# A change to a kernel

A Trainium2 kernel in raw Bass. Each change is traced through the code before it is run; then its result is given, and at the end why.

## The inputs

From the reference program:

~~~python
kernel_name = 'mk_decoder_postln_d4_seqx_r4_c4b520'
~~~

The reference program's inputs, by name, type and shape:

~~~text
x: float32 [8, 256, 256]
ctx_1024: float32 [8, 77, 256]
L0_attn_qkv_w: float32 [256, 768]
L0_attn_qkv_b: float32 [768]
L0_attn_w1_write: float32 [256, 64]
L0_attn_w2_write: float32 [256, 64]
L0_attn_w1_read: float32 [256, 64]
L0_attn_w2_read: float32 [256, 64]
L0_attn_kv_geo_w: float32 [256, 512]
L0_attn_out_w: float32 [256, 256]
L0_attn_out_b: float32 [256]
L0_attn_kv_gate: float32 []
L0_attn_mem_scale: float32 [16]
L0_attn_decay_logits: float32 [16]
L0_xattn_ln1_w: float32 [256]
L0_xattn_ln1_b: float32 [256]
L0_xattn_ln2_w: float32 [256]
L0_xattn_ln2_b: float32 [256]
L0_xattn_Wq: float32 [256, 1024]
L0_xattn_Wkv: float32 [256, 2048]
L0_xattn_Wo: float32 [1024, 256]
L0_ffn_router_w: float32 [256, 8]
L0_ffn_w1: float32 [8, 256, 256]
L0_ffn_w2: float32 [8, 256, 256]
L0_ffn_shared_gate_up: float32 [256, 512]
L0_ffn_shared_down: float32 [256, 256]
L0_ffn_shared_gate_w: float32 [256, 1]
L1_attn_Wq: float32 [256, 256]
L1_attn_bq: float32 [256]
L1_attn_Wk: float32 [256, 256]
L1_attn_bk: float32 [256]
L1_attn_Wv: float32 [256, 256]
L1_attn_bv: float32 [256]
L1_xattn_ln1_g: float32 [256]
L1_xattn_ln1_b: float32 [256]
L1_xattn_ln2_g: float32 [256]
L1_xattn_ln2_b: float32 [256]
L1_xattn_Wq: float32 [256, 1024]
L1_xattn_Wkv: float32 [256, 2048]
L1_xattn_Wo: float32 [1024, 256]
L1_ffn_expert_sel: float32 [16, 256]
L1_ffn_keys: float32 [16, 256, 64]
L1_ffn_values: float32 [16, 64, 256]
L1_ffn_route_scale: float32 [1]
L2_attn_Wq_w: float32 [256, 256]
L2_attn_Wq_b: float32 [256]
L2_attn_Wk_w: float32 [256, 256]
L2_attn_Wk_b: float32 [256]
L2_attn_Wv_w: float32 [256, 256]
L2_attn_Wv_b: float32 [256]
L2_attn_Wo_w: float32 [256, 256]
L2_attn_Wo_b: float32 [256]
L2_xattn_Wq: float32 [256, 256]
L2_xattn_bq: float32 [256]
L2_xattn_Wk: float32 [256, 256]
L2_xattn_bk: float32 [256]
L2_xattn_Wv: float32 [256, 256]
L2_xattn_bv: float32 [256]
L2_xattn_Wp: float32 [256, 256]
L2_xattn_bp: float32 [256]
L2_ffn_rhs: float32 [256, 256]
L3_attn_W_in: float32 [1024, 256]
L3_attn_b_in: float32 [1024]
L3_attn_W_gate: float32 [512, 256]
L3_attn_b_gate: float32 [512]
L3_attn_W_out: float32 [256, 512]
L3_attn_b_out: float32 [256]
L3_attn_A_log: float32 [512, 16]
L3_attn_B_mat: float32 [512, 16]
L3_attn_C_mat: float32 [512, 16]
L3_attn_D_vec: float32 [512]
L3_xattn_Wq: float32 [256, 256]
L3_xattn_bq: float32 [256]
L3_xattn_Wk: float32 [256, 256]
L3_xattn_bk: float32 [256]
L3_xattn_Wv: float32 [256, 256]
L3_xattn_bv: float32 [256]
L3_xattn_Wo: float32 [256, 256]
L3_xattn_bo: float32 [256]
L3_ffn_gate_w: float32 [256, 8]
L3_ffn_w1: float32 [8, 256, 1024]
L3_ffn_w2: float32 [8, 1024, 256]
~~~

## The kernel

This version passes the check below. Parts that the changes do not touch are left out, as marked.

~~~python
from collections import namedtuple
from contextlib import ExitStack
import numpy as np
import concourse.bass as bass
from concourse import mybir
F32 = mybir.dt.float32
BF16 = mybir.dt.bfloat16
I32 = mybir.dt.int32
U32 = mybir.dt.uint32
ALU = mybir.AluOpType
ACT = mybir.ActivationFunctionType
AX = mybir.AxisListType
P = 128
B = 8
T = 256
D = 256
C = D // P
TT = T // P
# ... lines 19 to 23 left out
CTX = 77
EPS = 1e-5
MASKED = -1e30
BANK = 512
W_COLS = 9984
DH16 = D // H
HB = 64
# ... lines 31 to 46 left out
    at, out = 0, {}
# ... lines 48 to 51 left out
CONST = columns([("ident", 128), ("causal", 128), ("causal_t", 128), ("block", 128), ("tri", 128), ("ones", 128),
# ... lines 53 to 58 left out
SCAN = columns([("wx", C * P), ("wd", C * P), ("wg", C * P), ("bx", 1), ("bd", 1), ("bg", 1), ("a_log", 16),
# ... lines 60 to 76 left out
def part(image, table, name, chunks=None):
    at, n = table[name]
    v = image[:, at:at + n]
    return v.rearrange("p (c n) -> p c n", c=chunks) if chunks else v
def tail_dve(nc, S, dve, meanwhile=None):
    for tt in range(TT):
        nc.vector.bn_stats(S.bst[:, tt, :], S.ysb[:, tt, :])
    dve.drain()
    for tt in range(TT):
        last = nc.vector.bn_aggr(S.mv[:, tt, :], S.bst[:, tt, :])
# ... lines 87 to 93 left out
    for tt in range(TT):
        last = nc.vector.tensor_scalar(S.yn[:, tt, :], S.ysb[:, tt, :], S.mv[:, tt, 0:1], S.rstd[:, tt:tt + 1],
                                       ALU.subtract, ALU.mult)
# ... lines 97 to 105 left out
def tail_pool(nc, S, pool, b):
# ... lines 107 to 109 left out
    nc.gpsimd.tensor_copy(S.x_nat[:, bass.ds(b * TT, TT), :], S.yn[:]).then_inc(S.yn_free, 1)
# ... lines 111 to 114 left out
        for tt in range(TT):
# ... lines 116 to 118 left out
def tail_act(nc, S, act, slot, b):
# ... lines 120 to 122 left out
    nc.scalar.activation(S.x_t[:, :, bass.ds(b * T, T)],
                         S.O[:, slot, :].rearrange("p (c t) -> p c t", c=C), ACT.Copy).then_inc(S.o_free[slot], 1)
def pool_residual(nc, S, pool, b, bias=None):
    pool.wait_ge(S.xres_free, 1)
    pool.sem_inc(S.xres_free, -1)
    x = S.x_nat[:, bass.ds(b * TT, TT), :]
    if bias is None:
        nc.gpsimd.tensor_copy(S.xres[:], x).then_inc(S.xres_ready, 1)
    else:
        for tt in range(TT):
            last = nc.gpsimd.tensor_tensor(S.xres[:, tt, :], S.x_nat[:, bass.ds(b * TT + tt, 1), :].rearrange("p a d -> p (a d)"), bias, ALU.add)
        last.then_inc(S.xres_ready, 1)
def dve_output(nc, S, dve, slot, meanwhile=None):
    dve.wait_ge(S.y_full, 1)
    dve.sem_inc(S.y_full, -1)
    dve.wait_ge(S.xres_ready, 1)
    dve.sem_inc(S.xres_ready, -1)
    nc.vector.tensor_tensor(S.ysb[:], S.O[:, slot, :].rearrange("p (t d) -> p t d", t=TT), S.xres[:], ALU.add)\
        .then_inc(S.o_free[slot], 1)
    dve.drain().then_inc(S.xres_free, 1)
    tail_dve(nc, S, dve, meanwhile)
def sync_x(nc, S, sp, b):
    sp.wait_ge(S.xc_free, 1)
    sp.sem_inc(S.xc_free, -1)
    sp.dma_start(S.xc[:, :, 1:1 + T], S.x_t[:, :, bass.ds(b * T, T)]).then_inc(S.xc_ready, 16)
def prefetch(nc, S, sp, k):
    if k < len(PACK):
        n = sum(w for _, w in PACK[k].values())
        sp.dma_start(S.arena[k % 2][:, 0:n], S.packs[k]).then_inc(S.weights_ready[k], 16)
Marks = namedtuple("Marks", "setup pads v_sb v_full k_full k_sb k_dma q_full q_sb q_dma s_full max_done neg_full neg_sb "
                            "neg_dma st_full exp_done pv_full attn_ready y_full yn_ready yt_full xt_done ln_stat "
# ... lines 154 to 160 stand in the diff
def cross16(nc, S, k, scale):
    W, TB, M = S.arena[k % 2], PACK[k], S.marks
    used = sum(n for _, n in TB.values())
    NK = B * CTX
    with ExitStack() as ctx:
        def sb(name, shape, dt=F32):
            return ctx.enter_context(nc.sbuf_tensor(f"{name}_{k}", shape, dt))
        v2 = W[:, used:used + B * H * 32].rearrange("p (b h m) -> p b h m", b=B, h=H)
        k_pad = W[:, used + B * H * 32:used + B * H * 32 + 4 * NK].rearrange("p (c n) -> p c n", c=4)
        prob_t = sb("prob_t", [P, C, 4, 2, T])
# ... lines 171 to 180 left out
        def bank(j):
            return S.R[:, j // 2, j % 2 * BANK:(j % 2 + 1) * BANK]
# ... lines 183 to 205 left out
        def _(pe):
# ... lines 207 to 231 left out
            def scores(b, qt):
                if qt == 0:
# ... lines 234 to 238 left out
                    else:
                        pe.wait_ge(M.exp_done, 2 * (b - 1))
# ... lines 241 to 254 left out
            def scores_t(b, t):
                if t == 0:
# ... lines 257 to 259 left out
                    else:
                        pe.wait_ge(M.exp_done, 2 * b)
                else:
                    pe.wait_ge(M.exp_done, 2 * b + 1)
# ... lines 264 to 269 left out
            def product(b, t):
                pe.wait_ge(M.exp_done, 2 * b + t + 1)
# ... lines 272 to 284 left out
                if t == 1:
                    last.then_inc(M.pv_full, 1)
            def output(b):
                pe.wait_ge(M.attn_ready, b + 1)
                if b >= 1:
                    pe.wait_ge(M.xt_done, b)
                for tt in range(TT):
                    for t in range(C):
                        last = nc.tensor.matmul(S_y[:, tt * D:(tt + 1) * D], attn_t[:, b % 2, t, tt * P:(tt + 1) * P], wo[:, t, :],
                                                start=(t == 0), stop=(t == C - 1))
                last.then_inc(M.y_full, 1)
            def transposed(b):
                pe.wait_ge(M.yn_ready, b + 1)
                for c in range(C):
                    for tt in range(TT):
                        last = nc.tensor.transpose(S_y[:, (c * TT + tt) * P:(c * TT + tt + 1) * P],
                                                   S.x_nat[:, b * TT + tt, c * P:(c + 1) * P], S.ident)
                last.then_inc(M.yt_full, 1)
# ... lines 303 to 339 left out
        def _(act):
            bk = part(W, TB, "bk")
            def queries(b):
                act.wait_ge(M.q_full, b + 1)
                for t in range(C):
                    last = nc.scalar.activation(q_pad[:, b % 3, 2 * t, :], S_q[:, t * T:(t + 1) * T], ACT.Identity,
                                                bias=bq_s[:, t:t + 1], scale=scale)
# ... lines 347 to 354 left out
            def transposed(b):
                act.wait_ge(M.yt_full, b + 1)
                nc.scalar.activation(S.x_t[:, :, b * T:(b + 1) * T], S_y.rearrange("p (c t) -> p c t", c=C), ACT.Copy)\
                    .then_inc(M.xt_done, 1)
# ... lines 359 to 382 left out
        def _(dve):
# ... lines 384 to 396 left out
            def residual(b):
                dve.wait_ge(M.y_full, b + 1)
                dve.wait_ge(M.xres_ready, b + 1)
                nc.vector.tensor_tensor(S.ysb[:], S_y.rearrange("p (t d) -> p t d", t=TT), xres[:, b % 2, :, :], ALU.add)
                dve.drain()
                for tt in range(TT):
                    nc.vector.bn_stats(S.bst[:, tt, :], S.ysb[:, tt, :])
                dve.drain()
                for tt in range(TT):
                    last = nc.vector.bn_aggr(S.mv[:, tt, :], S.bst[:, tt, :])
                last.then_inc(M.ln_stat, 1)
            def normalised(b):
                dve.wait_ge(M.rstd_ready, b + 1)
                for tt in range(TT):
                    last = nc.vector.tensor_scalar(S.x_nat[:, b * TT + tt, :], S.ysb[:, tt, :], S.mv[:, tt, 0:1],
                                                   S.rstd[:, tt:tt + 1], ALU.subtract, ALU.mult)
                last.then_inc(M.yn_ready, 1)
# ... lines 414 to 420 left out
            for pair in range(B // 2):
                dve.wait_ge(M.v_full, pair + 1)
                for s in range(2):
                    heads = S.O[0:CTX, pair % 2, :].rearrange("p (b g m) -> p b g m", b=2, m=32)[:, :, :, 16 * s:16 * s + 16]
                    bias = bv[0:CTX, :].rearrange("p (g m) -> p g m", m=32)[:, :, 16 * s:16 * s + 16]
# ... lines 426 to 446 left out
        def _(pool):
            bo = part(W, TB, "bo")
            def residual(b):
                for tt in range(TT):
                    last = nc.gpsimd.tensor_tensor(xres[:, b % 2, tt, :], S.x_nat[:, b * TT + tt, :], bo, ALU.add)
                last.then_inc(M.xres_ready, 1)
# ... lines 453 to 465 left out
def causal16(nc, S, k, scale):
    W, TB, M = S.arena[k % 2], PACK[k], S.marks
    used = sum(n for _, n in TB.values())
    with ExitStack() as ctx:
        def sb(name, shape, dt=F32):
            return ctx.enter_context(nc.sbuf_tensor(f"{name}_{k}", shape, dt))
# ... lines 472 to 513 left out
        def _(pe):
# ... lines 515 to 540 left out
            def scores(b, f):
# ... lines 542 to 559 left out
                for j in range(4):
                    last = nc.tensor.matmul(bank(j).rearrange("p (m n) -> p m n", m=m)[:, :, n - P:n], S.ident_b,
                                            causal.unsqueeze(1).to_broadcast([P, m, P]), start=False, stop=True,
                                            skip_group_check=True)
# ... lines 564 to 573 left out
            def scores_t(b, f):
# ... lines 575 to 582 left out
                for i, c in enumerate(range(4) if f == 2 else (2 * f, 2 * f + 1)):
                    for j in range(4):
                        nc.tensor.matmul(bank(j)[:, i * n:(i + 1) * n], k_pad[32 * j:32 * j + 17, b % 3, c, kt * P:(kt + 1) * P],
                                         q_pad[32 * j:32 * j + 17, b % 3, c, kt * P:T], start=(i == 0), stop=False,
                                         skip_group_check=True)
                m = BANK // n
                for j in range(4):
                    last = nc.tensor.matmul(bank(j).rearrange("p (m n) -> p m n", m=m)[:, :, 0:P], S.ident_b,
                                            causal_t.unsqueeze(1).to_broadcast([P, m, P]), start=False, stop=True,
                                            skip_group_check=True)
# ... lines 593 to 624 left out
            def transposed(b):
                pe.wait_ge(M.yn_ready, b + 1)
                if b + 4 < B:
                    pe.wait_ge(M.v_sb, b + 5)
                for c in range(C):
                    for tt in range(TT):
                        last = nc.tensor.transpose(S_y[:, (c * TT + tt) * P:(c * TT + tt + 1) * P],
                                                   S.x_nat[:, b * TT + tt, c * P:(c + 1) * P], S.ident)
                last.then_inc(M.yt_full, 1)
# ... lines 634 to 711 left out
            def transposed(b):
                act.wait_ge(M.yt_full, b + 1)
                nc.scalar.activation(S.x_t[:, :, b * T:(b + 1) * T], S_y.rearrange("p (c t) -> p c t", c=C), ACT.Copy)\
                    .then_inc(M.xt_done, 1)
# ... lines 716 to 777 left out
            def normalised(b):
                dve.wait_ge(M.rstd_ready, b + 1)
                for tt in range(TT):
                    last = nc.vector.tensor_scalar(S.x_nat[:, b * TT + tt, :], S.ysb[:, tt, :], S.mv[:, tt, 0:1],
                                                   S.rstd[:, tt:tt + 1], ALU.subtract, ALU.mult)
                last.then_inc(M.yn_ready, 1)
# ... lines 784 to 812 left out
            def residual(b):
                for tt in range(TT):
                    last = nc.gpsimd.tensor_tensor(xres[:, b % 2, tt, :], S.x_nat[:, b * TT + tt, :], bo, ALU.add)
                last.then_inc(M.xres_ready, 1)
# ... lines 817 to 831 left out
    W, TB, M = S.arena[k % 2], PACK[k], S.marks
    used = sum(n for _, n in TB.values())
    with ExitStack() as ctx:
        def sb(name, shape, dt=F32):
            return ctx.enter_context(nc.sbuf_tensor(f"{name}_{k}", shape, dt))
# ... lines 837 to 1052 left out
            def transposed(b):
                act.wait_ge(M.yt_full, b + 1)
                nc.scalar.activation(S.x_t[:, :, b * T:(b + 1) * T], S_y.rearrange("p (c t) -> p c t", c=C), ACT.Copy)\
                    .then_inc(M.xt_done, 1)
# ... lines 1057 to 1116 left out
            def normalised(b):
                dve.wait_ge(M.rstd_ready, b + 1)
                for tt in range(TT):
                    last = nc.vector.tensor_scalar(S.x_nat[:, b * TT + tt, :], S.ysb[:, tt, :], S.mv[:, tt, 0:1],
                                                   S.rstd[:, tt:tt + 1], ALU.subtract, ALU.mult)
                last.then_inc(M.yn_ready, 1)
# ... lines 1123 to 1159 left out
    W, TB, M = S.arena[k % 2], PACK[k], S.marks
    spare = S.arena[(k + 1) % 2]
    used = sum(n for _, n in TB.values())
# ... lines 1163 to 1165 left out
        at = [(i, name) for i in range(-AHEAD, B + 4) for name, of in jobs.items() if 0 <= i + of < B]
# ... lines 1167 to 1171 left out
        def sb(name, shape, dt=F32):
            return ctx.enter_context(nc.sbuf_tensor(f"{name}_{k}", shape, dt))
# ... lines 1174 to 1187 left out
        state = scratch(RT * T).rearrange("p (j t) -> p j t", j=RT)
# ... lines 1189 to 1393 left out
            def output(b):
                pe.wait_ge(M.attn_ready, b + 1)
                mixed_free(b + 3, "out")
                for tt in range(TT):
                    for t in range(C):
                        last = nc.tensor.matmul(S_y[:, tt * D:(tt + 1) * D], attn_t[:, b % 2, t, tt * P:(tt + 1) * P], wo[:, t, :],
                                                start=(t == 0), stop=(t == C - 1))
                last.then_inc(M.yd_full, 1)
            def transposed(b):
                pe.wait_ge(M.yn_ready, b + 1)
                mixed_free(b + 4, "tail")
                for c in range(C):
                    for tt in range(TT):
                        last = nc.tensor.transpose(S_y[:, (c * TT + tt) * P:(c * TT + tt + 1) * P],
                                                   S.x_nat[:, b * TT + tt, c * P:(c + 1) * P], S.ident)
                last.then_inc(M.ya_full, 1)
# ... lines 1410 to 1515 left out
            def transposed(b):
                mixed_full()
                nc.scalar.activation(S.x_t[:, :, b * T:(b + 1) * T], S_y.rearrange("p (c t) -> p c t", c=C), ACT.Copy)\
                    .then_inc(M.yb_done, 1)
# ... lines 1520 to 1629 left out
            def normalised(b):
                dve.wait_ge(M.rstd_ready, b + 1)
                for tt in range(TT):
                    last = nc.vector.tensor_scalar(S.x_nat[:, b * TT + tt, :], S.ysb[:, tt, :], S.mv[:, tt, 0:1],
                                                   S.rstd[:, tt:tt + 1], ALU.subtract, ALU.mult)
                last.then_inc(M.yn_ready, 1)
# ... lines 1636 to 1686 left out
            def residual(b):
                for tt in range(TT):
                    last = nc.gpsimd.tensor_tensor(xres[:, b % 2, tt, :], S.x_nat[:, b * TT + tt, :], bo, ALU.add)
                last.then_inc(M.xres_ready, 1)
# ... lines 1691 to 1722 left out
    W, TB, M = S.arena[k % 2], PACK[k], S.marks
    spare = S.arena[(k + 1) % 2]
    used = sum(n for _, n in TB.values())
# ... lines 1726 to 1741 left out
        at = PERCEIVER_JOBS.index(name)
        return job_at[b, at // 3, at % 3] + 1
    with ExitStack() as ctx:
        def sb(name, shape, dt=F32):
            return ctx.enter_context(nc.sbuf_tensor(f"{name}_{k}", shape, dt))
        q_t = [spare[:, 0:HP * T].rearrange("p (h t) -> p h t", h=HP), sb("q_t", [P, HP, T])[:]]
        at = HP * T
# ... lines 1749 to 1771 left out
        S_o, S_x = S.O[:, 0, :], S.O[:, 1, :]
# ... lines 1773 to 2038 left out
            def normalised(b):
                dve.wait_ge(M.rstd_ready, b + 1)
                for tt in range(TT):
                    last = nc.vector.tensor_scalar(S.x_nat[:, b * TT + tt, :], S.ysb[:, tt, :], S.mv[:, tt, 0:1],
                                                   S.rstd[:, tt:tt + 1], ALU.subtract, ALU.mult)
                last.then_inc(M.yn_ready, 1)
# ... lines 2045 to 2141 left out
    for tt in range(B * TT):
# ... lines 2143 to 2148 left out
    for tt in range(NT):
        nc.vector.max(top[:, tt, :], prob[:, tt, :])
    dve.drain()
    for tt in range(NT):
# ... lines 2153 to 2168 left out
def moe_silu(nc, S, k):
    W, TB = S.arena[k % 2], PACK[k]
    E, FC, NT = 8, 2, B * TT
    with ExitStack() as ctx:
        def sb(name, shape, dt=F32):
            return ctx.enter_context(nc.sbuf_tensor(f"{name}_{k}", shape, dt))
# ... lines 2175 to 2177 left out
        top = sb("top", [P, NT, 8])
# ... lines 2179 to 2191 left out
        def _(pe):
# ... lines 2193 to 2205 left out
            def outputs(src, w, slot):
# ... lines 2207 to 2332 left out
def moe_relu(nc, S, k):
    W, TB = S.arena[k % 2], PACK[k]
    E, EH, CHOSEN, NT = 16, 64, 4, B * TT
    HC = E * EH // P
    with ExitStack() as ctx:
        def sb(name, shape, dt=F32):
            return ctx.enter_context(nc.sbuf_tensor(f"{name}_{k}", shape, dt))
        prob = sb("prob", [P, NT, E])
        top = sb("top", [P, NT, 8])
# ... lines 2342 to 2357 left out
        def _(pe):
# ... lines 2359 to 2372 left out
            def outputs():
# ... lines 2374 to 2423 left out
        def _(dve):
# ... lines 2425 to 2447 left out
            with dve.Fori(0, B) as b:
# ... lines 2449 to 2458 left out
                dve.wait_ge(S.y_full, 1)
                dve.sem_inc(S.y_full, -1)
# ... lines 2461 to 2468 left out
def int8_product(nc, S, k):
    W, TB = S.arena[k % 2], PACK[k]
    with ExitStack() as ctx:
        def sb(name, shape, dt=F32):
            return ctx.enter_context(nc.sbuf_tensor(f"{name}_{k}", shape, dt))
# ... lines 2474 to 2488 left out
        def _(pe):
# ... lines 2490 to 2502 left out
            def product():
# ... lines 2504 to 2517 left out
                last.then_inc(S.y_full, 1)
# ... lines 2519 to 2528 left out
        def _(act):
            act.wait_ge(S.at_full, 1)
            act.sem_inc(S.at_full, -1)
            nc.scalar.activation(rhs_q[:].rearrange("p c n -> p (c n)"), S.O[:, 0, :], ACT.Copy).then_inc(S.o_free[0], 1)
            act.wait_ge(S.at_full, 1)
            act.sem_inc(S.at_full, -1)
            nc.scalar.activation(rhs_scale[:], S.O[:, 1, 0:D], ACT.Copy).then_inc(S.o_free[1], 1)
            act.drain().then_inc(S.setup_act, 1)
            def rows():
                act.wait_ge(S.at_full, 1)
                act.sem_inc(S.at_full, -1)
                nc.scalar.activation(lhs_q[:].rearrange("p c t -> p (c t)"), S.O[:, 0, :], ACT.Copy).then_inc(S.o_free[0], 1)
# ... lines 2541 to 2546 left out
        def _(dve):
            def quantise(out, x, scale, inv):
# ... lines 2549 to 2552 left out
                nc.vector.reciprocal(inv[:], scale[:])
# ... lines 2554 to 2560 left out
            def rows(b):
                quantise(lhs_i, S.x_nat[:, bass.ds(b * TT, TT), :], row_scale, row_inv).then_inc(S.q_full, 1)
            def output(b, meanwhile=None):
                dve.wait_ge(S.y_full, 1)
                dve.sem_inc(S.y_full, -1)
                for tt in range(TT):
                    last = nc.vector.scalar_tensor_tensor(S.ysb[:, tt, :], S.O[:, 0, tt * D:(tt + 1) * D], row_scale[:, tt:tt + 1],
# ... lines 2568 to 2570 left out
                nc.vector.tensor_tensor(S.ysb[:], S.ysb[:], S.x_nat[:, bass.ds(b * TT, TT), :], ALU.add)
# ... lines 2572 to 2575 left out
            for nb in range(C):
                nc.vector.tensor_copy(col_wide[:, nb, :], col_scale[:, nb:nb + 1].to_broadcast([P, P]))
            dve.drain().then_inc(S.setup_dve, 1)
            dve.wait_ge(S.setup_act, 1)
            dve.sem_inc(S.setup_act, -1)
            rows(0)
            with dve.Fori(0, B - 1) as b:
                output(b, lambda: rows(b + 1))
            output(B - 1)
        @block.gpsimd
# ... lines 2586 to 2640 stand in the diff
            prefetch(nc, S, sp, k + 1)
# ... lines 2642 to 2847 stand in the diff
                dve.drain()
                for tt in range(TT):
                    last = nc.vector.bn_aggr(S.mv[:, tt, :], S.bst[:, tt, :])
                last.then_inc(M.ln_stat, 1)
            def normalised(b):
                dve.wait_ge(M.rstd_ready, b + 1)
                for tt in range(TT):
# ... lines 2855 to 2896 stand in the diff
        def _(pool):
            for b in range(B):
                pool.wait_ge(M.ln_stat, b + 1)
                nc.gpsimd.tensor_scalar(S.rstd[:], S.mv[:, :, 1], EPS, None, ALU.add)
                pool.drain()
                nc.gpsimd.tensor_tensor(S.rstd[:], S.rstd[:], part(S.const, CONST, "neg_half")[:, 0:TT], ALU.pow)\
                    .then_inc(M.rstd_ready, 1)
            settle(pool, M.ln_stat, B)
def moe_capacity(nc, S, k, out):
    W, TB = S.arena[k % 2], PACK[k]
# ... lines 2907 to 2913 left out
    with ExitStack() as ctx:
        def sb(name, shape, dt=F32):
            return ctx.enter_context(nc.sbuf_tensor(f"{name}_{k}", shape, dt))
        prob = sb("prob", [P, NT, E3])
        total = sb("total", [P, NT])
        top = sb("top", [P, NT, 8])
# ... lines 2920 to 2931 left out
        to = sb("to", [P, NT], U32)
        back = sb("back", [P, NT], U32)
        gates = sb("gates", [P, NT])
# ... lines 2935 to 2946 left out
        def _(sp):
# ... lines 2948 to 2950 left out
            def rows(e, s):
# ... lines 2952 to 2980 left out
        def _(pe):
            gate = part(W, TB, "gate", C)
            tri, ones = part(S.const, CONST, "tri"), part(S.const, CONST, "ones")
# ... lines 2984 to 3009 left out
            def expert(s, last_one=False):
# ... lines 3011 to 3038 left out
                for t, n in ROWS:
# ... lines 3040 to 3042 left out
                    if t == 1:
                        last.then_inc(S.y_full, 1)
# ... lines 3045 to 3052 left out
        def _(act):
            act.wait_ge(S.max_ready, 1)
            act.sem_inc(S.max_ready, -1)
            nc.scalar.activation(prob[:], prob[:], ACT.Exp).then_inc(S.p_ready, 1)
# ... lines 3057 to 3217 left out
def decoder(nc, dram, layers=range(12)):
    with ExitStack() as ctx:
        S = Shared()
        def sb(name, shape, dt=F32):
            return ctx.enter_context(nc.sbuf_tensor(name, shape, dt))
# ... lines 3223 to 3226 left out
        S.max_ready = sem("max_ready")
        S.p_ready = sem("p_ready")
        S.o_full = sem("o_full")
        S.q_full = sem("q_full")
        S.v_full = sem("v_full")
        S.v_full_act = sem("v_full_act")
        S.h_full = sem("h_full")
        S.h_full_up = sem("h_full_up")
        S.y_full = sem("y_full")
        S.at_full = sem("at_full")
        S.yt_full = sem("yt_full")
        S.ln_stat = sem("ln_stat")
        S.ln_rstd = sem("ln_rstd")
        S.yn_ready_pe = sem("yn_ready_pe")
        S.yn_ready_pool = sem("yn_ready_pool")
        S.yn_free = sem("yn_free")
        S.x_ready = sem("x_ready")
        S.xres_ready = sem("xres_ready")
        S.xres_free = sem("xres_free")
        S.xc_ready = sem("xc_ready")
        S.xc_free = sem("xc_free")
        S.setup_act = sem("setup_act")
        S.setup_dve = sem("setup_dve")
        S.hid_free = sem("hid_free")
        S.h_ready = sem("h_ready")
        S.sg_ready = sem("sg_ready")
        S.sh_ready = sem("sh_ready")
        S.zeros_ready = sem("zeros_ready")
        S.slots_clear = sem("slots_clear")
        S.to_ready = sem("to_ready")
        S.scattered = sem("scattered")
        S.dispatched = sem("dispatched")
        S.combined = sem("combined")
        S.gathered = sems("gathered", 4)
        S.ye_free = sem("ye_free")
        S.ye_ready = sem("ye_ready")
        S.out_stored = sem("out_stored")
        S.r_free = sems("r_free")
        S.t_free = sems("t_free")
        S.o_free = sems("o_free")
        S.ew_ready = sems("ew_ready")
        S.ew_free = sems("ew_free")
        S.xe_ready = sems("xe_ready")
        S.xe_free = sems("xe_free")
        S.ye_stored = sems("ye_stored")
        S.weights_ready = sems("weights_ready", len(PACK))
        S.marks = Marks(*[sem(f"a_{name}") for name in Marks._fields])
        loaded = ctx.enter_context(nc.semaphore("loaded"))
        set_up = ctx.enter_context(nc.semaphore("set_up"))
        S.x_nat = sb("x_nat", [P, B * TT, D])
        S.x_pad = sb("x_t", [P, C, N + 1])
        S.x_t = S.x_pad[:, :, 0:N]
        S.ctx_t = sb("ctx_t", [P, C, B * CTX])
        S.const = sb("const", [P, sum(n for _, n in CONST.values())])
        S.masks = sb("masks", [P, 3, P], BF16)
        ident_b = sb("ident_b", [P, P], BF16)
        S.arena = [sb(f"arena{i}", [P, W_COLS]) for i in range(2)]
        S.xc = sb("xc", [P, C, 1 + T])
        S.xres = sb("xres", [P, TT, D])
        S.ysb = sb("ysb", [P, TT, D])
        S.yn = sb("yn", [P, TT, D])
        S.bst = sb("bst", [P, TT, 6])
        S.mv = sb("mv", [P, TT, 2])
        S.rstd = sb("rstd", [P, TT])
        S.ident = part(S.const, CONST, "ident")
        S.ident_b = ident_b[:]
        S.R = ctx.enter_context(nc.psum_tensor("R", [P, 2, 2 * BANK], F32))
        S.T = ctx.enter_context(nc.psum_tensor("T", [P, 2, BANK], F32))
        S.O = ctx.enter_context(nc.psum_tensor("O", [P, 2, BANK], F32))
        S.packs = [dram[f"pack{i}"] for i in range(len(PACK))]
        S.ctx_dram, S.w1_dram, S.w2_dram = dram["ctx"], dram["w1"], dram["w2"]
        S.xe_dram = nc.dram_tensor("slots_in", (E3 * CAP + N, D), F32, kind="Internal").ap()
        S.ye_dram = nc.dram_tensor("slots_out", (E3 * CAP + 1, D), F32, kind="Internal").ap()
# ... lines 3300 to 3376 left out
    win, wg = np.asarray(i[s + "W_in"]), np.asarray(i[s + "W_gate"])
    b_in, bg = np.asarray(i[s + "b_in"]), np.asarray(i[s + "b_gate"])
    DI = wg.shape[0]
    col = lambda v: np.asarray(v).reshape(-1, 1)
    scan = []
# ... lines 3382 to 3412 left out
    const = cat(np.eye(P), np.where(j <= p, 0, MASKED), np.where(p <= j, 0, MASKED), np.where(p // 64 == j // 64, 0, MASKED),
                (p <= j) * 1.0, np.ones((P, P)), np.maximum(steps, 0), (steps > 0) * 1.0, rep(np.arange(16)),
                np.full((P, 16), -0.5), np.full((P, 64), 0.5), p * 1.0,
                (p // DH16 == np.arange(HT)) * 1.0, (p // LW == np.arange(H)) * 1.0, even * 1.0, ~even * 1.0, sel)
# ... lines 3417 to 3431 left out
~~~

## The check

Each version is built for the chip and then run in the instruction-level simulator with its race detector on. The run must end, and the outputs must be finite and agree with the reference within bounds. A version can fail by a data race, a semaphore race, a deadlock, NaN or inf, wrong values, a read of memory that it has not written, or a refusal by the build. The simulator fills memory that was never written with NaN and refuses most reads of bytes that still belong to an earlier tile.

## Change 1, to the kernel above

~~~diff
--- before.py
+++ after.py
@@ -154,7 +154,7 @@
                             "rstd_ready xres_ready y_read c_in c_stat c_rstd cn_ready cnt_sb first_done x_done xa_full "
                             "xd_full t_full pt_dve pt_act o_full rec_ready rows_ready recb_sb lat_stat lat_rstd lat_ready spare_free qb_done yb_done qa_full qd_full ya_full "
                             "yd_full feat_ready kg_ready line_ready lam_exp "
-                            "setup_bc g_done prod_done state_done state_used diag_done odd_full odd_sb")
+                            "setup_bc g_done prod_done state_done state_used diag_done odd_full odd_sb d_done")
 def settle(engine, mark, total):
     engine.wait_ge(mark, total)
     engine.sem_inc(mark, -total)
@@ -2586,55 +2586,42 @@
         def _(pool):
             with pool.Fori(0, B) as b:
                 tail_pool(nc, S, pool, b)
-SCAN_GROUPS = ((0, BANK), (BANK, 2 * BANK), (3 * BANK, BANK))
 def selective_scan(nc, S, k):
     W, TB, M = S.arena[k % 2], PACK[k], S.marks
     spare = S.arena[(k + 1) % 2]
     used = sum(n for _, n in TB.values())
-    CT, NS, DEEP, HELD, WIDE = 4, 16, 3, 6, 2 * BANK
-    UNITS = [(g, ct) for g in range(len(SCAN_GROUPS)) for ct in range(CT)]
-    STEPS = len(UNITS) * NS
+    CT, NS, DEEP, HELD, PAIR = 4, 16, 6, 10, 2
+    UNITS = B // PAIR * CT
+    STEPS = UNITS * NS
     with ExitStack() as ctx:
         def sb(name, shape, dt=F32):
             return ctx.enter_context(nc.sbuf_tensor(f"{name}_{k}", shape, dt))
-        decay = W[:, used:used + DEEP * WIDE].rearrange("p (s n) -> p s n", s=DEEP)
-        u = W[:, used + DEEP * WIDE:used + (DEEP + 2) * WIDE].rearrange("p (s n) -> p s n", s=2)
-        top = W_COLS - HELD * WIDE
+        decay = W[:, used:used + DEEP * BANK].rearrange("p (s n) -> p s n", s=DEEP)
+        top = W_COLS - HELD * BANK
         state = spare[:, top:W_COLS].rearrange("p (s n) -> p s n", s=HELD)
-        xp = sb("xp", [P, 2, WIDE])
-        odd = sb("odd", [P, WIDE])
-        delta = sb("delta", [P, 2, WIDE])
-        gated = sb("gated", [P, 2, CT, WIDE])
+        delta = sb("delta", [P, 2, BANK])
+        xp = sb("xp", [P, 2, BANK])
+        u = sb("u", [P, 2, BANK])
+        gated = sb("gated", [P, 3, BANK])
+        odd = sb("odd", [P, BANK])
         neg_a = sb("neg_a", [P, CT, NS])
         bc = sb("bc", [P, CT, NS])
+        half_bg = sb("half_bg", [P, CT, 1])
         diag = sb("diag", [P, CT, NS, HB])
         skip = sb("skip", [P, CT, P])
-        ysb = sb("ysb_own", [P, 2, TT, D])
         swap = sb("swap", [P, P])
         halves = sb("halves", [P, HB])
+        ysb = sb("ysb_own", [P, 2, TT, D])
         scan = part(W, TB, "scan", CT)
+        S_d, S_x = S.T[:, 0, :], S.T[:, 1, :]
         def of(name, ct):
             at, n = SCAN[name]
             return scan[:, ct, at:at + n]
-        def matrix(name, ct):
-            return of(name, ct).rearrange("p (c n) -> p c n", c=C)
-        def width(i):
-            return SCAN_GROUPS[UNITS[i][0]][1]
-        def batches(g):
-            at, n = SCAN_GROUPS[g]
-            return range(at // T, (at + n) // T)
-        def step_of(b):
-            for g in range(len(SCAN_GROUPS)):
-                if b in batches(g):
-                    return (g + 1) * CT * NS + 3 + 4 * (b - batches(g)[0])
-        def out_bank(b):
-            return S.T[:, 0, :] if b == B - 1 else S.O[:, 0, :]
-        def turn_bank(b):
-            return S.T[:, 1, :] if b == B - 1 else S.O[:, 1, :]
-        def job_psum(i, name):
-            n = width(i)
-            at = BANK if n == BANK and name == "x" else 0
-            return S.T[:].rearrange("p a n -> p (a n)")[:, at:at + n]
+        def all_of(name):
+            at, n = SCAN[name]
+            return scan[:, :, at:at + n]
+        def sums(i, a):
+            return S.R[:, i % 2, a * BANK:(a + 1) * BANK]
         block = ctx.enter_context(nc.Block())
         @block.sync
         def _(sp):
@@ -2642,206 +2629,196 @@
         @block.tensor
         def _(pe):
             wout = part(W, TB, "wout", CT)
-            jobs = [0]
-            def project(i, name):
-                g, ct = UNITS[i]
-                first, n = SCAN_GROUPS[g]
-                if name == "x" and n == BANK:
-                    if jobs[0] > 1:
-                        pe.wait_ge(M.qb_done, jobs[0] - 1)
-                elif jobs[0]:
-                    pe.wait_ge(M.qb_done, jobs[0])
-                w, psum = matrix("w" + name, ct), job_psum(i, name)
-                for ch in range(n // BANK):
-                    for c in range(C):
-                        last = nc.tensor.matmul(psum[:, ch * BANK:(ch + 1) * BANK], w[:, c, :],
-                                                S.x_t[:, c, first + ch * BANK:first + (ch + 1) * BANK],
-                                                start=(c == 0), stop=(c == C - 1))
-                last.then_inc(M.qa_full, 1)
-                jobs[0] += 1
+            def project(i, name, psum, full):
+                g, ct = i // CT, i % CT
+                w = of(name, ct).rearrange("p (c n) -> p c n", c=C)
+                for c in range(C):
+                    last = nc.tensor.matmul(psum, w[:, c, :], S.x_t[:, c, g * BANK:(g + 1) * BANK], start=(c == 0), stop=(c == C - 1))
+                last.then_inc(full, 1)
+            def deltas(i):
+                if i >= 1:
+                    pe.wait_ge(M.g_done, i)
+                project(i, "wd", S_d, M.qa_full)
+            def gates(i):
+                pe.wait_ge(M.d_done, i + 1)
+                project(i, "wg", S_d, M.qa_full)
+            def inputs(i):
+                if i >= 1:
+                    pe.wait_ge(M.x_done, i)
+                project(i, "wx", S_x, M.qd_full)
             def skipped(i):
-                g, ct = UNITS[i]
-                if i >= 1:
-                    pe.wait_ge(M.prod_done, i)
+                if i >= 2:
+                    pe.wait_ge(M.prod_done, i - 1)
                 pe.wait_ge(M.x_done, i + 1)
-                for ch in range(width(i) // BANK):
-                    nc.tensor.matmul(S.R[:, 0, ch * BANK:(ch + 1) * BANK], skip[:, ct, :],
-                                     xp[:, i % 2, ch * BANK:(ch + 1) * BANK], start=True, stop=False, skip_group_check=True)
+                nc.tensor.matmul(sums(i, 0), skip[:, i % CT, :], xp[:, i % 2, :], start=True, stop=False, skip_group_check=True)
             def summed(i, n):
-                g, ct = UNITS[i]
                 q = i * NS + n
                 if n == 0 and 0 < i < CT:
                     pe.wait_ge(M.diag_done, i)
                 pe.wait_ge(M.state_done, q + 2)
-                for ch in range(width(i) // BANK):
-                    cols = slice(ch * BANK, (ch + 1) * BANK)
-                    for a in range(2):
-                        for h in range(2):
-                            rows, to = slice(h * HB, (h + 1) * HB), (h + a) % 2 * HB
-                            last = nc.tensor.matmul(S.R[to:to + HB, a, cols], diag[rows, ct, n + a, :],
-                                                    state[rows, (q + a) % HELD, cols], start=(a == 1 and n == 0),
-                                                    stop=False, skip_group_check=True)
+                for a in range(2):
+                    for h in range(2):
+                        rows, to = slice(h * HB, (h + 1) * HB), (h + a) % 2 * HB
+                        last = nc.tensor.matmul(sums(i, a)[to:to + HB, :], diag[rows, i % CT, n + a, :], state[rows, (q + a) % HELD, :],
+                                                start=(a == 1 and n == 0), stop=False, skip_group_check=True)
                 last.then_inc(M.state_used, 2)
             def swapped(i):
                 pe.wait_ge(M.odd_sb, i + 1)
-                for ch in range(width(i) // BANK):
-                    cols = slice(ch * BANK, (ch + 1) * BANK)
-                    last = nc.tensor.matmul(S.R[:, 0, cols], swap[:], odd[:, cols], start=False, stop=True, skip_group_check=True)
-                last.then_inc(M.pv_full, 1)
-            def output(b):
-                g = 0 if b in batches(0) else 1 if b in batches(1) else 2
-                at = (b - batches(g)[0]) * T
-                if b == batches(g)[0]:
-                    pe.wait_ge(M.prod_done, CT * (g + 1))
-                if b >= 1:
-                    pe.wait_ge(M.y_read, b if b < B - 1 else b - 1)
-                for tt in range(TT):
-                    y = out_bank(b)[:, tt * D:(tt + 1) * D]
-                    for c in range(CT):
-                        nc.tensor.matmul(y, gated[:, g % 2, c, at + tt * P:at + (tt + 1) * P], wout[:, c, :],
-                                         start=(c == 0), stop=False)
-                    last = nc.tensor.matmul(y, part(S.const, CONST, "ones")[0:1, :], part(W, TB, "bo")[0:1, :],
-                                            start=False, stop=True)
-                last.then_inc(M.y_full, 1)
+                nc.tensor.matmul(sums(i, 0), swap[:], odd[:], start=False, stop=True, skip_group_check=True).then_inc(M.pv_full, 1)
+            def output(i):
+                g, ct = i // CT, i % CT
+                if ct == 0:
+                    if g >= 1:
+                        pe.wait_ge(M.xt_done, PAIR * g)
+                    for s in range(PAIR):
+                        for tt in range(TT):
+                            nc.tensor.matmul(S.O[:, s, tt * D:(tt + 1) * D], part(S.const, CONST, "ones")[0:1, :],
+                                             part(W, TB, "bo")[0:1, :], start=(tt == 0), stop=False, skip_group_check=True)
+                pe.wait_ge(M.prod_done, i + 1)
+                for s in range(PAIR):
+                    for tt in range(TT):
+                        at = s * T + tt * P
+                        last = nc.tensor.matmul(S.O[:, s, tt * D:(tt + 1) * D], gated[:, i % 3, at:at + P], wout[:, ct, :],
+                                                start=False, stop=(ct == CT - 1), skip_group_check=True)
+                    if ct == CT - 1:
+                        last.then_inc(M.y_full, 1)
             def transposed(b):
                 pe.wait_ge(M.yn_ready, b + 1)
-                if 1 <= b < B - 1:
-                    pe.wait_ge(M.xt_done, b)
                 for c in range(C):
                     for tt in range(TT):
-                        last = nc.tensor.transpose(turn_bank(b)[:, (c * TT + tt) * P:(c * TT + tt + 1) * P],
+                        last = nc.tensor.transpose(S.O[:, b % PAIR, (c * TT + tt) * P:(c * TT + tt + 1) * P],
                                                    S.x_nat[:, b * TT + tt, c * P:(c + 1) * P], S.ident)
                 last.then_inc(M.yt_full, 1)
-            outputs = {step_of(b): b for b in range(B - 2)}
-            turns = {step_of(b) + 8: b for b in range(B - 2)}
             pe.wait_ge(S.weights_ready[k], 16)
-            for name in "dxg":
-                project(0, name)
+            deltas(0)
+            inputs(0)
+            gates(0)
             pe.wait_ge(M.setup, 1)
-            for i in range(len(UNITS)):
+            for i in range(UNITS):
+                g, ct = i // CT, i % CT
                 skipped(i)
                 for n in range(0, NS, 2):
                     summed(i, n)
-                    q = i * NS + n + 1
-                    if i + 1 < len(UNITS) and n in (0, 2, 6):
-                        project(i + 1, {0: "d", 2: "x", 6: "g"}[n])
-                    if q in outputs:
-                        output(outputs[q])
-                    if q in turns:
-                        transposed(turns[q])
+                    if n == 0:
+                        if g >= 1 and ct == 1:
+                            transposed(PAIR * g - 1)
+                        if i + 1 < UNITS:
+                            deltas(i + 1)
+                    if n == 2:
+                        if i >= 1:
+                            swapped(i - 1)
+                        if i + 1 < UNITS:
+                            inputs(i + 1)
+                    if n == 6 and i + 1 < UNITS:
+                        gates(i + 1)
+                    if n == 8 and i >= 1:
+                        output(i - 1)
+                    if n == 14 and g >= 1 and ct == 0:
+                        transposed(PAIR * g - 2)
                 pe.drain().then_inc(M.odd_full, 1)
-                swapped(i)
-            output(B - 2)
-            output(B - 1)
+            swapped(UNITS - 1)
+            output(UNITS - 1)
             transposed(B - 2)
             transposed(B - 1)
             settle(pe, M.setup, 1)
-            settle(pe, M.qb_done, jobs[0])
-            settle(pe, M.x_done, len(UNITS))
+            settle(pe, M.d_done, UNITS)
+            settle(pe, M.g_done, UNITS)
+            settle(pe, M.x_done, UNITS)
             settle(pe, M.diag_done, CT - 1)
             settle(pe, M.state_done, STEPS)
-            settle(pe, M.odd_sb, len(UNITS))
-            settle(pe, M.prod_done, len(UNITS))
-            settle(pe, M.y_read, B)
+            settle(pe, M.odd_sb, UNITS)
+            settle(pe, M.prod_done, UNITS)
             settle(pe, M.yn_ready, B)
             settle(pe, M.xt_done, B)
         @block.scalar
         def _(act):
-            jobs = [0]
-            def evacuated(i, name, dst, func):
-                g, ct = UNITS[i]
-                jobs[0] += 1
-                act.wait_ge(M.qa_full, jobs[0])
-                nc.scalar.activation(dst, job_psum(i, name), func, bias=of("b" + name, ct)).then_inc(M.qb_done, 1)
             def deltas(i):
-                evacuated(i, "d", delta[:, i % 2, 0:width(i)], ACT.Relu)
+                act.wait_ge(M.qa_full, 2 * i + 1)
+                nc.scalar.activation(delta[:, i % 2, :], S_d, ACT.Relu, bias=of("bd", i % CT)).then_inc(M.d_done, 1)
             def inputs(i):
-                evacuated(i, "x", xp[:, i % 2, 0:width(i)], ACT.Identity)
-                act.drain().then_inc(M.x_done, 1)
+                act.wait_ge(M.qd_full, i + 1)
+                nc.scalar.activation(xp[:, i % 2, :], S_x, ACT.Identity, bias=of("bx", i % CT)).then_inc(M.x_done, 1)
             def gates(i):
-                g, ct = UNITS[i]
-                evacuated(i, "g", gated[:, g % 2, ct, 0:width(i)], ACT.Sigmoid)
-                act.drain().then_inc(M.g_done, 1)
+                act.wait_ge(M.qa_full, 2 * i + 2)
+                nc.scalar.activation(gated[:, i % 3, :], S_d, ACT.Tanh, bias=half_bg[:, i % CT, :], scale=0.5).then_inc(M.g_done, 1)
             def decays(i, n):
-                g, ct = UNITS[i]
                 q = i * NS + n
                 if q >= DEEP:
                     act.wait_ge(M.state_done, q - DEEP + 1)
-                nb = width(i) // T
-                nc.scalar.activation(decay[:, q % DEEP, 0:width(i)].rearrange("p (b t) -> p b t", b=nb)[:, :, 1:T],
-                                     delta[:, i % 2, 0:width(i)].rearrange("p (b t) -> p b t", b=nb)[:, :, 1:T], ACT.Exp,
-                                     scale=neg_a[:, ct, n:n + 1]).then_inc(M.exp_done, 1)
+                nc.scalar.activation(decay[:, q % DEEP, :].rearrange("p (b t) -> p b t", b=PAIR)[:, :, 1:T],
+                                     delta[:, i % 2, :].rearrange("p (b t) -> p b t", b=PAIR)[:, :, 1:T], ACT.Exp,
+                                     scale=neg_a[:, i % CT, n:n + 1]).then_inc(M.exp_done, 1)
             def diagonal(ct, n):
                 last = nc.scalar.activation(diag[:, ct, n, :], halves[:], ACT.Identity, scale=bc[:, ct, n:n + 1])
                 if n == NS - 1:
                     last.then_inc(M.diag_done, 1)
             def odd_part(i):
                 act.wait_ge(M.odd_full, i + 1)
-                nc.scalar.activation(odd[:, 0:width(i)], S.R[:, 1, 0:width(i)], ACT.Copy).then_inc(M.odd_sb, 1)
+                nc.scalar.activation(odd[:], sums(i, 1), ACT.Copy).then_inc(M.odd_sb, 1)
             def transposed(b):
                 act.wait_ge(M.yt_full, b + 1)
-                nc.scalar.activation(S.x_t[:, :, b * T:(b + 1) * T], turn_bank(b).rearrange("p (c t) -> p c t", c=C), ACT.Copy)\
+                nc.scalar.activation(S.x_t[:, :, b * T:(b + 1) * T], S.O[:, b % PAIR, :].rearrange("p (c t) -> p c t", c=C), ACT.Copy)\
                     .then_inc(M.xt_done, 1)
-            turns = {step_of(b) + 12: b for b in range(B - 2)}
             act.wait_ge(S.weights_ready[k], 16)
-            at, _ = SCAN["a_log"]
-            nc.scalar.activation(neg_a[:], scan[:, :, at:at + NS], ACT.Exp)
+            nc.scalar.activation(neg_a[:], all_of("a_log"), ACT.Exp)
             act.drain()
             nc.scalar.activation(neg_a[:], neg_a[:], ACT.Copy, scale=-1.0)
             deltas(0)
             inputs(0)
+            act.drain()
             act.wait_ge(M.setup_bc, 1)
-            for i in range(len(UNITS)):
-                g, ct = UNITS[i]
+            for i in range(UNITS):
+                g, ct = i // CT, i % CT
                 for n in range(NS):
                     decays(i, n)
-                    q = i * NS + n
-                    if i == 0 and n == 3:
+                    if i == 0 and n == 4:
                         gates(0)
-                    if i >= 1 and n == 3:
-                        odd_part(i - 1)
-                    if i + 1 < len(UNITS):
+                    if i + 1 < CT:
+                        diagonal(i + 1, n)
+                    if n == 6:
+                        if i >= 1:
+                            odd_part(i - 1)
+                        if g >= 1 and ct == 1:
+                            transposed(PAIR * g - 2)
+                    if n == 8 and g >= 1 and ct == 1:
+                        transposed(PAIR * g - 1)
+                    if i + 1 < UNITS:
                         if n == 9:
                             deltas(i + 1)
-                        if n == 10:
+                        if n == 11:
                             inputs(i + 1)
-                        if n == 13:
+                        if n == 14:
                             gates(i + 1)
-                    if i + 1 < CT:
-                        diagonal(i + 1, n)
-                    if q in turns:
-                        transposed(turns[q])
-            odd_part(len(UNITS) - 1)
+            odd_part(UNITS - 1)
             transposed(B - 2)
             transposed(B - 1)
             settle(act, M.setup_bc, 1)
-            settle(act, M.qa_full, jobs[0])
-            settle(act, M.odd_full, len(UNITS))
+            settle(act, M.qa_full, 2 * UNITS)
+            settle(act, M.qd_full, UNITS)
+            settle(act, M.odd_full, UNITS)
             settle(act, M.yt_full, B)
         @block.vector
         def _(dve):
             def weighted(i):
-                n = width(i)
-                dve.wait_ge(M.qb_done, 3 * i + 2)
-                nc.vector.tensor_tensor(u[:, i % 2, 0:n], xp[:, i % 2, 0:n], delta[:, i % 2, 0:n], ALU.mult)
+                dve.wait_ge(M.d_done, i + 1)
+                dve.wait_ge(M.x_done, i + 1)
+                nc.vector.tensor_tensor(u[:, i % 2, :], xp[:, i % 2, :], delta[:, i % 2, :], ALU.mult)
             def scanned(i, n):
                 q = i * NS + n
                 dve.wait_ge(M.exp_done, q + 1)
                 if q >= HELD:
                     dve.wait_ge(M.state_used, q - HELD + 1)
-                nc.vector.tensor_tensor_scan(state[:, q % HELD, 0:width(i)], decay[:, q % DEEP, 0:width(i)],
-                                             u[:, i % 2, 0:width(i)], 0.0, ALU.mult, ALU.add).then_inc(M.state_done, 1)
+                nc.vector.tensor_tensor_scan(state[:, q % HELD, :], decay[:, q % DEEP, :], u[:, i % 2, :], 0.0, ALU.mult, ALU.add)\
+                    .then_inc(M.state_done, 1)
             def product(i):
-                g, ct = UNITS[i]
-                n = width(i)
                 dve.wait_ge(M.pv_full, i + 1)
                 dve.wait_ge(M.g_done, i + 1)
-                nc.vector.tensor_tensor(gated[:, g % 2, ct, 0:n], gated[:, g % 2, ct, 0:n], S.R[:, 0, 0:n], ALU.mult)\
+                nc.vector.scalar_tensor_tensor(gated[:, i % 3, :], gated[:, i % 3, :], 1.0, sums(i, 0), ALU.add, ALU.mult)\
                     .then_inc(M.prod_done, 1)
             def residual(b):
                 dve.wait_ge(M.y_full, b + 1)
-                nc.vector.tensor_tensor(ysb[:, b % 2, :, :], out_bank(b).rearrange("p (t d) -> p t d", t=TT),
-                                        S.x_nat[:, b * TT:(b + 1) * TT, :], ALU.add).then_inc(M.y_read, 1)
+                nc.vector.tensor_tensor(ysb[:, b % 2, :, :], S.O[:, b % PAIR, :].rearrange("p (t d) -> p t d", t=TT),
+                                        S.x_nat[:, b * TT:(b + 1) * TT, :], ALU.add)
                 dve.drain()
                 for tt in range(TT):
                     nc.vector.bn_stats(S.bst[:, tt, :], ysb[:, b % 2, tt, :])
@@ -2855,42 +2832,43 @@
                     last = nc.vector.tensor_scalar(S.x_nat[:, b * TT + tt, :], ysb[:, b % 2, tt, :], S.mv[:, tt, 0:1],
                                                    S.rstd[:, tt:tt + 1], ALU.subtract, ALU.mult)
                 last.then_inc(M.yn_ready, 1)
-            outputs = {step_of(b) + 5: b for b in range(B - 2)}
-            norms = {step_of(b) + 7: b for b in range(B - 2)}
             dve.wait_ge(S.weights_ready[k], 16)
-            b_at, c_at = SCAN["b"][0], SCAN["c0"][0]
-            nc.vector.tensor_tensor(bc[:], scan[:, :, b_at:b_at + NS], scan[:, :, c_at:c_at + NS], ALU.mult)
+            nc.vector.scalar_tensor_tensor(bc[:], all_of("b"), 0.5, all_of("c0"), ALU.mult, ALU.mult)
+            nc.vector.tensor_scalar(half_bg[:], all_of("bg"), 0.5, None, ALU.mult)
             nc.vector.tensor_tensor(halves[:], S.ident[:, 0:HB], S.ident[:, HB:P], ALU.add)
             dve.drain().then_inc(M.setup_bc, 1)
             nc.vector.memset(decay.rearrange("p s (b t) -> p (s b) t", t=T)[:, :, 0:1], 0.0)
             for ct in range(CT):
-                nc.vector.tensor_scalar(skip[:, ct, :], S.ident, of("d", ct), None, ALU.mult)
+                nc.vector.tensor_scalar(skip[:, ct, :], S.ident, of("d", ct), 0.5, ALU.mult, ALU.mult)
             nc.vector.tensor_copy(swap[:, 0:HB], S.ident[:, HB:P])
             nc.vector.tensor_copy(swap[:, HB:P], S.ident[:, 0:HB])
             nc.vector.tensor_tensor(diag[:, 0, :, :], halves[:].unsqueeze(1).to_broadcast([P, NS, HB]),
                                     bc[:, 0, :].unsqueeze(2).to_broadcast([P, NS, HB]), ALU.mult).then_inc(M.setup, 1)
             weighted(0)
             dve.drain()
-            for i in range(len(UNITS)):
+            for i in range(UNITS):
+                g, ct = i // CT, i % CT
+                leaving = g >= 1 and ct == 0
                 for n in range(NS):
                     scanned(i, n)
-                    q = i * NS + n
-                    if n == 3 and i >= 1:
+                    if n == 6 and i >= 1:
                         product(i - 1)
-                    if n == 11 and i + 1 < len(UNITS):
+                    if n == 8 and i + 1 < UNITS:
                         weighted(i + 1)
-                    if q in outputs:
-                        residual(outputs[q])
-                    if q in norms:
-                        normalised(norms[q])
-            product(len(UNITS) - 1)
+                    if n == 11 and leaving:
+                        residual(PAIR * g - 2)
+                    if n == 13 and leaving:
+                        normalised(PAIR * g - 2)
+                        residual(PAIR * g - 1)
+                    if n == 15 and leaving:
+                        normalised(PAIR * g - 1)
+            product(UNITS - 1)
             for b in (B - 2, B - 1):
                 residual(b)
                 normalised(b)
             settle(dve, M.exp_done, STEPS)
             settle(dve, M.state_used, STEPS)
-            settle(dve, M.pv_full, len(UNITS))
-            settle(dve, M.g_done, len(UNITS))
+            settle(dve, M.pv_full, UNITS)
             settle(dve, M.y_full, B)
             settle(dve, M.rstd_ready, B)
         @block.gpsimd
~~~

### Trace

1. The hunks in order.
 - `Marks` gains `d_done`.
 - Constants: `SCAN_GROUPS` goes. Units become 4 groups x 4 channel tiles = 16, each 512 columns, so STEPS = 256. DEEP is 6, HELD is 10.
 - Buffers: `decay` in W, `state` at the top of `spare`, and own `u`, `xp`, `delta` (2 slots), `gated` (3 slots), `odd`, `half_bg`.
 - PSUM: `S_d`/`S_x` are the two T banks, `sums(i, a)` is R bank (i%2, a), outputs and turns use O bank b%2.
 - PE: new waits `g_done`, `d_done`, `x_done`; output accumulates per channel tile; swapped, output and transposed move.
 - ACT: Tanh with halved scale and bias; the drains after inputs and gates go.
 - DVE: halved `bc` and `skip`, `scalar_tensor_tensor` product, new positions; `y_read` and `qb_done` are no longer used here.

2. Space. `decay` takes 6*512 = 3072 columns after `used`; decay plus u took 5120 before. `state` starts at 9984-5120 = 4864 against 3840 before, so the prefetch of the next pack has more clearance. `gated` falls from 8192 to 1536 columns, and the other new buffers are no larger in sum. Nothing grows except `half_bg`, 4 columns.

3. Arithmetic. Sigmoid(x) = 0.5(1 + tanh(x/2)). The tanh uses `scale=0.5` and `bias=half_bg`, giving tanh(0.5x + 0.5bg). The product is (gated + 1)*sums, and sums carries the 0.5 through `bc` and `skip`. The odd part is built from the same `diag`, both the DVE tile 0 and the ACT tiles 1 to 3. The factor is applied exactly once.

4. T bank 0 is shared by deltas and gates. PE order is d0, x0, g0, d1, x1, g1; `qa_full` reads 1, 2, 3, 4, and ACT waits 2i+1 and 2i+2. `deltas(i)` waits `g_done >= i`, and `gates(i)` waits `d_done >= i+1`, so each overwrite follows the ACT read. Bank 1 has `x_done >= i`.

5. The removed ACT drains: can `decays(i+1, 0)` read a `delta` still in flight from `deltas(i+1)` at n=9? Between them `gates(i+1)` at n=14 waits `qa_full >= 2i+4`. PE posts that only after `pe.wait_ge(M.d_done, i + 2)`, and `d_done` is posted by the deltas activation itself. That loop through PE replaces the drain. For unit 0 there is an explicit `act.drain()`, which also covers the negated `neg_a`.

6. DVE `u`: `weighted(i+1)` at n=8, read by `scanned(i+1, 0)`. The Trainium skill's VectorE page says that same-engine read-after-write wants a semaphore. The scan waits `exp_done` 16(i+1)+1; that decay waited `state_done` 16(i+1)-5, which is scan (i,10), queued after the weighted op on a FIFO engine. So it is ordered. At setup `dve.drain()` stands after `weighted(0)` and the decay memset, which covers 6*2 = 12 columns, all slots; ACT writes only 1:T.

7. Rings. `decay`: q=6 waits `state_done >= 1`, freeing slot 0. `state`: q=10 waits `state_used >= 1`, met at 2, after steps 0 and 1 are consumed. `xp` and `delta`, unit i: `qd_full`/`qa_full` come after PE's `skipped(i-2)`, and ACT at n=9 in unit i-1 has waited `state_done` 16(i-1)+4, later than DVE `weighted(i-2)`.

8. `gated` slot i%3: the old reader is `output(i-3)`, issued in unit i-2 at n=8. ACT's `gates(i)` waits for PE's gates projection in unit i-1 at n=6, later in program order, and the TensorE page has matmuls finish in program order. The DVE product of i-3 came before that output through `prod_done`. Closed.

9. R banks. `skipped(i)` overwrites sums(i-2,0), guarded by `prod_done >= i-1`. `summed(i,0)` restarts sums(i-2,1), which `odd_part(i-2)` reads; PE already passed `odd_sb >= i-1` in `swapped(i-2)` during unit i-1. `odd` itself is rewritten after `odd_full` i, drained after the previous swap. The two row halves write different quadrants of one bank, so no row tiles meet.

10. O banks. In `output(4g)` the first bias matmul has start for tt=0 only; by the PSUM page it clears the whole bank's bits, so the tt=1 bias overwrites and later tiles add. Is bank s still in use? `xt_done >= 2g` follows ACT's copies, which follow the transposes, which follow `yn_ready` and hence `residual`. For g=1, `output(3)` in unit 4 at n=8 posts `y_full` twice. DVE reads bank 0 at n=11 and bank 1 at n=13, while PE transposes into bank 0 only at n=14, after `yn_ready` 1. No shared bank.

11. Deadlock, first unit: PE `deltas(1)` waits `g_done` 1. ACT reaches `gates(0)` after decay 4, needing no state wait because 4 < 6. Passes.

12. Middle unit i=5 (g=1, ct=1). PE n=0: transposed(1) needs DVE's normalised(1) from unit 4 n=15, done. deltas(6) needs `g_done` 6, done in unit 4. n=2: swapped(4) needs ACT odd_part(4) at n=6; the ACT decay there needs `state_done` 81, the first scan. DVE product(4) at n=6 then proceeds. DVE at n=8 waits `x_done` 7: ACT n=8 transposed(1) has its `yt_full`, n=9 deltas(6) has its projection, and decay 11 needs `state_done` 86, which DVE passed. inputs(6) was projected at PE n=2. PE n=6 needs ACT n=9. PE n=8 `output(4)` needs `xt_done` 2, from ACT n=8. No cycle.

13. Unit 4, leaving: DVE n=11 needs `output(3)` at PE n=8, whose `summed` needs scan 9. PE n=14 needs scan 15, after DVE's normalised(0) and residual(1). Neither scan 14 nor 15 needs more than `state_used` 70, reached by PE n=4. Clear. At the end: swapped(15), product(15), output(15), residuals 6 and 7, turns 6 and 7 run in a chain.

14. Settling. PE lowers `d_done`, `g_done`, `x_done`, `state_done` after `yn_ready` 8 was met, which follows DVE's last waits; ACT's last `state_done` wait precedes the exps that DVE consumed. Totals: `qa_full` 32, `qd_full` 16, `y_full` 8, `diag_done` 3, the step marks 256. The largest step count was 192 before; the Trainium skill does not say that a semaphore cannot hold 256.

15. Operands: `half_bg[:, ct, :]` is [P,1], written before the drain that posts `setup_bc`, which ACT awaits. The product has one PSUM tensor input. `bc` and `skip` forms mix a pointer scalar or tensors with an immediate, legal.

16. No fault found. The riskiest new access is ACT reading `delta` without a drain, closed by `pe.wait_ge(M.d_done, i + 1)` ahead of the gates projection. The expectation is that it passes; the residual doubt is the race detector's view of orderings carried through PE.

Verdict before the run: it passes the check (chance of passing: 86 in 100).

### Result

The version passed the check. It also gave the right result on a Trainium2 chip.

## Why change 1 passed

A near version failed with a data race:

~~~text
RaceCondition: Single-core race (core 0)
READ(delta_9) without proper synchronization with prior op WRITE(delta_9) which is Activation instruction #1598, but this READ is only synchronized with Activation instructions through #1596.
Prior Instruction I-23091 : ACT Activation wait:S[a_qa_full]>=1 out=[dt.float32@delta_9_set:[[1024, 128], [1, 512]]] in=[dt.float32@T_set:[[1024, 128], [1, 512]], dt.float32@arena1_set+2049:[[9984, 128], [1, 1]], 1, 0] func=ActivationFunctionType.Relu  update:S[a_d_done]++1
[cut]
~~~

From that version to this one:

~~~diff
--- before.py
+++ after.py
@@ -2766,4 +2766,5 @@
             deltas(0)
             inputs(0)
+            act.drain()
             act.wait_ge(M.setup_bc, 1)
             for i in range(UNITS):
~~~

The riskiest access is `decays(0, 0)`, whose Exp reads `delta[:, 0, :]`, written on the same engine by `deltas(0)`. For every later unit the ordering goes through PE: ACT's `gates(i + 1)` waits `2 * (i + 1) + 2` on `qa_full`, and PE issues that projection only after `d_done` reaches i+2, so the delta write is complete before `decays(i + 1, 0)`.

Unit 0 has no such loop, because `gates(0)` stands at n == 4, behind five decays. There only `act.drain()` after `inputs(0)` orders write and read; `setup_bc` comes from DVE and says nothing about ACT. The old kernel had the same protection inside `inputs`: `act.drain().then_inc(M.x_done, 1)`.

The near version differs by that one line. Its message names the Relu that waits `a_qa_full` >= 1 and updates `a_d_done`, instruction #1598, as the unsynchronised write; the read is synchronised only through #1596. The reader is not printed; it is likely the first decay.

The rule that decides is the message's: queue order does not order a same-engine read after a write. The Trainium skill's VectorE page agrees, measuring stale same-engine reads on trn2, one with a ScalarE accumulator output as scale. The near version on a chip: not run.

The trace in hindsight. The forecast was right. Step 5 decided it: it asked whether a decay can read `delta` in flight, closed later units by the `d_done` loop through PE, and unit 0 by the `act.drain()`, which the near version's race confirms. Step 16 names only the `gates` projection wait; that line does not serve unit 0. The pass settles the doubt about orderings carried through PE in this simulator, and the 256-count marks ran there and on the chip.

To carry over. When per-unit drains are removed because a cross-engine handshake replaces them, check the prologue separately: the first unit may read its data before that handshake stands in the queue.
